# A change to a kernel

A Trainium2 kernel in raw Bass. Each change is traced through the code before it is run; then its result is given, and at the end why.

## The inputs

The reference program's inputs, by name, type and shape:

~~~text
L0_attn_x: float32 [8, 1024, 256]
L0_attn_Wq: float32 [256, 256]
L0_attn_Wk: float32 [256, 256]
L0_attn_Wv: float32 [256, 256]
L0_attn_Wo: float32 [256, 256]
L0_attn_Wa: float32 [256, 16]
L0_attn_ba: float32 [16]
L0_attn_Wb: float32 [256, 16]
L0_attn_bb: float32 [16]
L0_attn_Wgd: float32 [256, 128]
L0_attn_Wgu: float32 [128, 256]
L0_attn_rms_w: float32 [16, 16]
L0_attn_qcw: float32 [256, 4]
L0_attn_qcb: float32 [256]
L0_attn_kcw: float32 [256, 4]
L0_attn_kcb: float32 [256]
L0_attn_vcw: float32 [256, 4]
L0_attn_vcb: float32 [256]
L0_ffn_gate_w: float32 [256, 8]
L0_ffn_w1: float32 [8, 256, 512]
L0_ffn_b1: float32 [8, 512]
L0_ffn_ln1_g: float32 [8, 512]
L0_ffn_ln1_b: float32 [8, 512]
L0_ffn_w2: float32 [8, 512, 256]
L0_ffn_b2: float32 [8, 256]
L0_ffn_ln_g: float32 [256]
L0_ffn_ln_b: float32 [256]
~~~

## The kernel

This version passes the check below. Parts that the changes do not touch are left out, as marked.

~~~python
from contextlib import ExitStack
import concourse.bass as bass
from concourse import mybir
F32 = mybir.dt.float32
F16 = mybir.dt.float16
I32 = mybir.dt.int32
ALU = mybir.AluOpType
ACT = mybir.ActivationFunctionType
AX = mybir.AxisListType.X
P = 128
B, T, D = 8, 1024, 256
H, DH = 16, 16
E, HID = 8, 512
TB = 128
NB = T // TB
KC = D // P
MC = HID // P
TAPS = 4
HALO = TAPS - 1
GRP = 3 * KC
HB = B // 2
HT = HB * TB
NG = NB * B
NTOK = NG * P
ROWS = 512
TILES = 2 * NTOK // ROWS + E - 1
SLOTS = TILES * ROWS
XW = D + 1
BIG = 32768.0
RING = 4
UNITS = 2 * GRP + 2 + 2 + 4
STORED = UNITS - 2
CH = 4
NCH = TB // CH
PAIRS = CH * (CH - 1) // 2
PAIRD = PAIRS + CH
MID = 16
LN_EPS = 1e-5
RMS_EPS = 1e-6
NORM_MIN = 1e-12
MAGIC = float(0x5F3759DF)
def bass_delta_moe(nc, x, wqkv, cw, wab, wgd, wgu, wo, gate, w1, w2, b2, rows, cols, out):
    ctx = ExitStack()
    with ctx:
        def sb(name, shape, dt=F32):
            return ctx.enter_context(nc.sbuf_tensor(name, shape, dt))
        def ps(name, shape, dt=F32):
            return ctx.enter_context(nc.psum_tensor(name, shape, dt))
        def sem(name):
            return ctx.enter_context(nc.semaphore(name))
        def dram(name, shape, dt=F32):
            return nc.dram_tensor(name, shape, dt, kind="Internal").ap()
# ... lines 53 to 59 left out
        ys_dram = dram("ys_scratch", (SLOTS, D))
# ... lines 61 to 67 left out
        tri = sb("tri", [P, P])
        ones = sb("ones", [P, P])
        ones16 = sb("ones16", [2, P], F16)
        over_hid = sb("over_hid", [P, P])
        below = sb("below", [P, E, E])
        minus_half = sb("minus_half", [P, 1])
        CONSTS = (1.5, -1.0)
        consts = sb("consts", [P, len(CONSTS)])
        seg = sb("seg", [P, E, NG])
        thr = sb("thr", [P, NTOK // ROWS])
        kio = sb("kio", [P, TILES])
        WPW = KC * TAPS * 3 * D
# ... lines 80 to 92 left out
        NCOL = cols.shape[1]
# ... lines 94 to 97 left out
        ECOL = 3 * MC
        expert_cols = cols_sb[:, GRP + 3:GRP + 3 + E * ECOL].rearrange("p (e n m) -> p e n m", e=E, n=3)
        b1_col = expert_cols[:, :, 2, :]
        b1_mean = sb("b1_mean", [P, E])
        b1_ctr = sb("b1_ctr", [P, E, MC])
        w_mean = sb("w_mean", [P, E * KC])
        x_in = sb("x_in", [P, RING, D])
        xn_row = sb("xn_row", [P, RING, D])
        xhl = sb("xhl", [P, RING, 2 * D], F16)
        junk = sb("junk", [P, 2, HID])
        stat = sb("stat", [P, RING, 6])
        rowpair = sb("rowpair", [P, RING, 2, XW])
        xT_flat = sb("xT", [P, 2 * 2 * KC * B * (HALO + TB)], F16)
# ... lines 111 to 114 left out
        logits = sb("logits", [P, NG, E])
        og = sb("og", [P, KC, B * TB])
        og_parts = og[:, :, :].rearrange("p k c -> p (k c)").rearrange("p (n c) -> p n c", n=4)
        shifted = og_parts[:, 0, :].rearrange("p (g e) -> p g e", e=E)
        expd = og_parts[:, 1, :].rearrange("p (g e) -> p g e", e=E)
# ... lines 120 to 126 left out
        nt_e = sb("nt_e", [P, E])
        bt_e = sb("bt_e", [P, E])
        end_e = sb("end_e", [P, E])
        small_cmp = sb("small_cmp", [P, 2, TILES * E])
        etile_f = sb("etile_f", [P, TILES])
        etile = sb("etile", [P, TILES], I32)
        posf = sb("posf", [P, 2, NG])
        posi = sb("posi", [P, 2, NG], I32)
# ... lines 135 to 139 left out
        qg = sb("qg", [P, NCH, CH, DH])
# ... lines 141 to 144 left out
        CSQ = CH * DH * DH
        prod_w = tmp[:, 0:CSQ]
        prod_q = tmp[:, CSQ:2 * CSQ]
        outer = tmp[:, 2 * CSQ:3 * CSQ]
        oj = kg
        o_out = qg[:, :, :, :].rearrange("p n c i -> p (n c i)").rearrange("p (j t) -> p j t", j=DH)
        norm2 = sb("norm2", [P, 2, TB])
        nsq = sb("nsq", [P, 2, TB])
        rinv = sb("rinv", [P, 2, TB])
# ... lines 154 to 163 left out
        HG = NG // 4
# ... lines 165 to 170 left out
        XTW = 2 * 2 * KC * ROWS
# ... lines 172 to 182 left out
        act_sb = passing[:, 2 * HID:2 * HID + 2 * MC * 2 * P].rearrange("p (a m t) -> p a m t", a=2, m=MC)
        y_sb = sb("y_sb", [P, 2, 2, D])
        fstat = sb("fstat", [P, RING, 6])
        s_sb = sb("s_sb", [P, 2, D])
        oT_v = wp_flat[:, 0:2 * KC * B * TB].bitcast(F32).rearrange("p (g b t) -> p g b t", g=KC, b=B)
        x_ps = ps("x_ps", [P, 2, 2, HT], F16)
        h_ps = ps("h_ps", [P, 2, HT])
        t_ps = ps("t_ps", [P, MC, 2 * P])
        y_ps = ps("y_ps", [P, 2, D])
        l_ps = ps("l_ps", [P, HT])
        def unit_ps(i):
            return h_ps[:, i, :] if i < 2 else t_ps[:, 2 * (i - 2):2 * (i - 1), :].rearrange("p a b -> p (a b)")
# ... lines 195 to 202 left out
        gmax gexp dgate sel_ready pre_full ddisp pos_ready et_ready
        pair_in0 pair_in1 pair_in2 pair_in3 pair_w scat0 scat1 scat2 scat3
        xe_in0 xe_in1 w1_e0 w1_e1 w2_e0 w2_e1 x_tr x_ev wt_done h_full sq_done var_done r_done t_done t_tr g_done y_full y_ev y_out0 y_out1
        fx_in0 fx_in1 fx_in2 fx_in3 ga0 ga1 ga2 ga3 f_add f_acc fsum fneg fctr fsum2 fvar frstd z_norm fmul z_ready z_silu
        z_out0 z_out1 z_out2 z_out3
        og_in oT_in og_done s_full s_free ax_in0 ax_in1 ax_in2 ax_in3 a_mul res_done out0 out1 out2 out3""".split()
        s = {n: sem(n) for n in names}
        def ring(name, n=RING):
            return [s[f"{name}{i}"] for i in range(n)]
        x_in_s, xn_out_s, xh_out_s, stage_out_s = ring("x_in"), ring("xn_out"), ring("xh_out"), ring("stage_out")
        pair_in_s, scat_s, fx_in_s, ga_s = ring("pair_in"), ring("scat"), ring("fx_in"), ring("ga")
        z_out_s, ax_in_s, out_s = ring("z_out"), ring("ax_in"), ring("out")
        w1_raw_s, xe_in_s, w1_e_s, w2_e_s, y_out_s = ring("w1_raw", 2), ring("xe_in", 2), ring("w1_e", 2), ring("w2_e", 2), ring("y_out", 2)
        N_CONST = 13 + len(CONSTS)
        N_IN = 9
        N_STORE = NB * STORED
        def stage_index(tau, w):
            return tau * STORED + (w if w < 2 * GRP else w - 2)
# ... lines 221 to 228 left out
        y_flat = y_sb[:, :, :, :].rearrange("p a c d -> p (a c d)")
        brow16 = og_parts[0:E, 0:2, :].rearrange("p a c -> p (a c)")[:, 0:HID + D].bitcast(F16).rearrange("p (h c) -> p h c", h=2)
        w1_raw = y_flat.rearrange("p (s h) -> p s h", s=2)
        w1_ctr = s_sb[:, :, :].rearrange("p s d -> p (s d)")
        w1_parts = work[:, 0:KC * HID].bitcast(F16).rearrange("p (h k c) -> p h k c", h=2, k=KC)
        zeros = pair_flat[:, 0:MC * XW].rearrange("p (c w) -> p c w", c=MC)
        block = ctx.enter_context(nc.Block())
        def tile_of(dram_, n):
            tau, b = n // B, n % B
            return dram_[b, tau * TB:(tau + 1) * TB, :]
        @block.sync
        def _(sp):
# ... lines 241 to 267 left out
            def row_step(n):
                sl = n % RING
                sp.wait_ge(s["xn_ready"], n + 1)
                if n + RING < NG:
                    sp.dma_start(x_in[:, sl, :], tile_of(x, n + RING)).then_inc(x_in_s[sl], 16)
                sp.dma_start(xn_dram[n], xn_row[:, sl, :]).then_inc(xn_out_s[sl], 16)
                sp.wait_ge(s["xlo_ready"], n + 1)
                sp.dma_start(xh_dram[n], xhl[:, sl, :].bitcast(F32)).then_inc(xh_out_s[sl], 16)
# ... lines 276 to 295 left out
            def stage_total(slot, upto):
                n = 0
                for i in range(slot, upto, RING):
                    w = i % STORED
                    n += 32 if 2 * GRP <= w < 2 * GRP + 2 else 16
                return n
            def load_heads(tau):
                for sl in range(RING):
                    sp.wait_ge(stage_out_s[sl], stage_total(sl, (tau + 1) * STORED))
                if tau >= 1:
                    sp.wait_ge(s["heads_free"], tau)
                for src, dst in ((1, 0), (0, 1), (2, 2)):
                    sp.dma_start(kqv[:, dst, :, :].rearrange("p d t -> p (d t)"),
                                 qkv_dram[tau, src].rearrange("b (h d) t -> (b h) (d t)", h=H)).then_inc(s["heads_in"], 16)
                for which, dst in ((0, decay[:, :]), (1, beta[:, :])):
                    sp.dma_start(dst, ab_dram[tau, which].rearrange("b h t -> (b h) t")).then_inc(s["heads_in"], 16)
            def store_o(tau):
                sp.wait_ge(s["o_ready"], tau + 1)
                sp.dma_start(o_dram[tau].rearrange("b (h j) t -> (b h) (j t)", h=H),
                             o_out.rearrange("p j t -> p (j t)")).then_inc(s["o_out"], 16)
            for n in range(4):
                row_step(n)
            for n in range(4, B):
                row_step(n)
            for tau in range(NB):
                for w in range(UNITS):
# ... lines 322 to 327 left out
                    if tau in (1, 2):
                        k0 = ((tau - 1) * UNITS + w)
                        if k0 < TILES:
                            sp.dma_start(xs_dram.rearrange("(k c p) w -> k p c w", c=MC, p=P)[k0], zeros).then_inc(s["zero_out"], 16)
                if tau == 0:
                    load_heads(0)
                if tau == 2:
                    load_heads(1)
            store_o(0)
            load_heads(2)
            sp.wait_ge(s["zero_out"], TILES * 16)
            for sl in range(RING):
                sp.wait_ge(xh_out_s[sl], NG // RING * 16)
                sp.wait_ge(xn_out_s[sl], NG // RING * 16)
            def pair_load(g):
                sl = g % RING
                if g >= RING:
                    sp.wait_ge(scat_s[sl], g // RING * 32)
                for a in range(2):
                    sp.dma_start(rowpair[:, sl, a, 0:D], xh_dram[g]).then_inc(pair_in_s[sl], 16)
            for g in range(NG):
                pair_load(g)
# ... lines 350 to 357 left out
            def load_rows(k):
                sl = k % 2
                if k >= 2:
                    sp.wait_ge(s["x_tr"], 2 * (k - 1))
                    sp.wait_ge(s["wt_done"], k - 1)
                sp.dma_start(x_e[:, sl, :, :], xs_dram.rearrange("(k c p) w -> k p c w", c=MC, p=P)[k]).then_inc(xe_in_s[sl], 16)
# ... lines 364 to 379 left out
            def store_y(u):
                sp.wait_ge(s["y_ev"], 2 * u + 2)
                sp.dma_start(ys_view[u], y_sb[:, u % 2, :, :]).then_inc(y_out_s[u % 2], 16)
            for k in range(2):
                load_rows(k)
                load_w1(k)
            for k in range(TILES):
# ... lines 387 to 391 left out
                store_y(2 * k + 1)
                if k == 0:
                    load_heads(3)
                if k == 11:
                    store_o(2)
                    load_heads(4)
                if k == 30:
                    store_o(3)
                    load_heads(5)
            def xn_load(g):
                sl = g % RING
                if g >= RING:
                    sp.wait_ge(s["z_silu"], g - RING + 1)
                sp.dma_start(x_in[:, sl, :], xn_dram[g]).then_inc(fx_in_s[sl], 16)
            for g in range(RING):
                xn_load(g)
            for g in range(NG):
                if g == NG - 12:
                    store_o(4)
                    load_heads(6)
                sp.wait_ge(s["z_silu"], g + 1)
                sp.dma_start(z_dram[g], xhl[:, g % RING, :].bitcast(F32)).then_inc(z_out_s[g % RING], 16)
                if g + RING < NG:
# ... lines 415 to 417 left out
            def res_load(g):
                sl = g % RING
                if g >= RING:
                    sp.wait_ge(s["res_done"], g - RING + 1)
                sp.dma_start(x_in[:, sl, :], tile_of(x, g)).then_inc(ax_in_s[sl], 16)
                sp.dma_start(xn_row[:, sl, :], z_dram[g]).then_inc(ax_in_s[sl], 16)
            for g in range(RING):
                res_load(g)
            for tau in range(NB):
# ... lines 427 to 438 left out
                for b in range(B):
                    n = tau * B + b
                    sp.wait_ge(s["res_done"], n + 1)
                    sp.dma_start(tile_of(out, n), rowpair[:, n % RING, 0, 0:D]).then_inc(out_s[n % RING], 16)
                    if n + RING < NG:
                        res_load(n + RING)
# ... lines 445 to 447 left out
        def _(pe):
            def split3(out_, w_hi, w_lo, x_hi, x_lo, n, of):
                parts = ((w_hi, x_hi), (w_hi, x_lo), (w_lo, x_hi))
                for i, (a_, b_) in enumerate(parts):
                    last = nc.tensor.matmul(out_, a_, b_, start=(n == 0 and i == 0), stop=(n == of - 1 and i == 2))
                return last
            pe.wait_ge(s["const_ready"], N_CONST)
            pe.wait_ge(s["w_in"], N_IN * 16)
            nc.tensor.matmul(l_ps[:, 0:E * MC].rearrange("p (e m) -> p e m", m=MC), over_hid[:, :], b1_col,
                             start=True, stop=True).then_inc(s["b1_ps"], 1)
            pe.wait_ge(s["setup_done"], 1)
            pe.wait_ge(s["b1_ready"], 1)
            def transposes(n):
                sl = n % RING
                pe.wait_ge(s["xlo_ready"], n + 1)
                if n >= 2:
                    pe.wait_ge(s["tr_free"], n - 1)
                for h in range(2):
                    for k in range(KC):
                        last = nc.tensor.transpose(xtr_ps[:, n % 2, h, k, :], xhl[:, sl, h * D + k * P:h * D + (k + 1) * P], ident16[:, :])
                last.then_inc(s["tr_full"], 1)
            def xpart(tau, h, k, half):
                return xT[:, tau % 2, h, k, half * HB:(half + 1) * HB, HALO:]
# ... lines 471 to 549 left out
            def turn(u):
                if u >= 1:
                    pe.wait_ge(s["g_done"], MC * u)
                for c in range(2):
                    pe.wait_ge(s["t_done"], 2 * u + c + 1)
                    for m in range(MC):
                        last = nc.tensor.transpose(t_ps[:, m, c * P:(c + 1) * P], t_sb[:, c, m * P:(m + 1) * P], ident[:, :])
                        if c == 1:
                            last.then_inc(s["t_tr"], 1)
                        elif m == MC - 1:
                            last.then_inc(s["t_tr"], 1)
# ... lines 561 to 594 left out
        def _(act):
            A = nc.scalar.activation
# ... lines 597 to 612 left out
            def norm(n):
                sl = n % RING
                act.wait_ge(s["xpow"], n + 1)
                if n >= RING:
                    act.wait_ge(xn_out_s[sl], n // RING * 16)
                    act.wait_ge(xh_out_s[sl], n // RING * 16)
                    act.wait_ge(s["tr_full"], n - RING + 1)
                A(xn_row[:, sl, :], x_in[:, sl, :], ACT.Copy, scale=stat[:, sl, 4:5]).then_inc(s["xn_ready"], 1)
                act.wait_ge(s["xn_ready"], n + 1)
                A(xhl[:, sl, 0:D], xn_row[:, sl, :], ACT.Copy).then_inc(s["xhi_ready"], 1)
            def columns(n):
                tau, b = n // B, n % B
                act.wait_ge(s["tr_full"], n + 1)
                if tau >= 2 and b == 0:
                    act.wait_ge(s["u_full"], (tau - 1) * UNITS - 4)
                    act.wait_ge(s["halo_done"], tau)
                A(xT[:, tau % 2, :, :, b, HALO:].rearrange("p h k t -> p (h k) t"),
                  xtr_ps[:, n % 2, :, :, :].rearrange("p h k t -> p (h k) t"), ACT.Copy).then_inc(s["tr_free"], 1)
# ... lines 631 to 652 left out
            def stage_total(slot, upto):
                n = 0
                for i in range(slot, upto, RING):
                    w = i % STORED
                    n += 32 if 2 * GRP <= w < 2 * GRP + 2 else 16
                return n
# ... lines 659 to 682 left out
            def rows_ev(k):
                sl = k % 2
                act.wait_ge(xe_in_s[sl], 16 * (k // 2 + 1))
                if k >= 2:
                    act.wait_ge(s["y_ev"], 4 * (k - 1))
                A(w_slot[:, sl, :], x_e[:, sl, :, D:D + 1].rearrange("p c w -> p (c w)"), ACT.Copy).then_inc(s["wt_done"], 1)
                for j in range(KC):
                    act.wait_ge(s["x_tr"], 2 * k + j + 1)
                    if k >= 2:
                        act.wait_ge(s["h_full"], 4 * (k - 1))
                    A(xt_e[:, sl, j, :, :].rearrange("p h r -> p (h r)"), x_ps[:, j, :, :].rearrange("p h r -> p (h r)"),
                      ACT.Copy).then_inc(s["x_ev"], 1)
# ... lines 695 to 707 left out
            def gelu(u):
                k = u // 2
                sl = k % 2
                if u % 2 == 0:
                    act.wait_ge(w2_e_s[sl], 48 * (k // 2 + 1))
                if u >= 2:
                    act.wait_ge(s["y_full"], 2 * (u - 1))
                for m in range(MC):
                    act.wait_ge(s["t_tr"], 5 * u + (m // 2) * 2 + 3)
                    A(act_sb[:, u % 2, m, :], t_ps[:, m, :], ACT.Gelu, bias=ecol_sb[:, sl, 1, m:m + 1],
                      scale=ecol_sb[:, sl, 0, m:m + 1]).then_inc(s["g_done"], 1)
            def out_ev(u):
                k, hf = u // 2, u % 2
                if u >= 2:
                    act.wait_ge(y_out_s[u % 2], 16 * (u // 2))
                for c in range(2):
                    act.wait_ge(s["y_full"], 2 * u + 2)
                    A(y_sb[:, u % 2, c, :], y_ps[:, c, :], ACT.Copy, scale=w_slot[:, k % 2, 2 * hf + c:2 * hf + c + 1]).then_inc(s["y_ev"], 1)
# ... lines 726 to 740 left out
            def fstats(g):
                sl = g % RING
                st = fstat[:, sl, :]
                act.wait_ge(s["f_acc"], g + 1)
                A(junk[:, 0, 0:D], x_in[:, sl, :], ACT.Identity, accum_out=st[:, 0:1]).then_inc(s["fsum"], 1)
                act.wait_ge(s["fsum"], g + 1)
                A(st[:, 1:2], st[:, 0:1], ACT.Copy, scale=-1.0 / D).then_inc(s["fneg"], 1)
                act.wait_ge(s["fneg"], g + 1)
                A(x_in[:, sl, :], x_in[:, sl, :], ACT.Identity, bias=st[:, 1:2]).then_inc(s["fctr"], 1)
                act.wait_ge(s["fctr"], g + 1)
                A(junk[:, 0, 0:D], x_in[:, sl, :], ACT.Square, accum_out=st[:, 2:3]).then_inc(s["fsum2"], 1)
                act.wait_ge(s["fsum2"], g + 1)
                A(st[:, 3:4], st[:, 2:3], ACT.Copy, scale=1.0 / D, bias=LN_EPS).then_inc(s["fvar"], 1)
            def fscale(g):
                sl = g % RING
                act.wait_ge(s["frstd"], g + 1)
                A(x_in[:, sl, :], x_in[:, sl, :], ACT.Copy, scale=fstat[:, sl, 4:5]).then_inc(s["z_norm"], 1)
            def fsilu(g):
                sl = g % RING
                act.wait_ge(s["z_ready"], g + 1)
                if g >= RING:
                    act.wait_ge(z_out_s[sl], g // RING * 16)
                A(xhl[:, sl, :].bitcast(F32), x_in[:, sl, :], ACT.Silu).then_inc(s["z_silu"], 1)
# ... lines 764 to 770 left out
            for n in range(NG):
                act.wait_ge(s["s_full"], n + 1)
                if n >= 2:
                    act.wait_ge(s["a_mul"], n - 1)
                A(s_sb[:, n % 2, :], so_ps[n % 2], ACT.Copy).then_inc(s["s_free"], 1)
        @block.gpsimd
        def _(pool):
            G = nc.gpsimd
            G.memset(ident[:, :], 0.0).then_inc(s["const_ready"], 1)
            G.memset(tri[:, :], 1.0).then_inc(s["const_ready"], 1)
            G.memset(below[:, :, :], 1.0).then_inc(s["const_ready"], 1)
            G.memset(seg[:, :, :], 1.0).then_inc(s["const_ready"], 1)
            pool.wait_ge(s["const_ready"], 4)
            G.affine_select(out=ident[:, :], in_=ident[:, :], compare_op=ALU.not_equal, fill=1.0, base=0,
                            pattern=[[-1, P]], channel_multiplier=1).then_inc(s["const_ready"], 1)
            G.affine_select(out=tri[:, :], in_=tri[:, :], compare_op=ALU.is_gt, fill=0.0, base=0,
                            pattern=[[1, P]], channel_multiplier=-1).then_inc(s["const_ready"], 1)
            G.affine_select(out=below[:, :, :], in_=below[:, :, :], compare_op=ALU.is_gt, fill=0.0, base=0,
                            pattern=[[1, E], [-1, E]], channel_multiplier=0).then_inc(s["const_ready"], 1)
            G.memset(seg[:, :, 0:1], 0.0).then_inc(s["const_ready"], 1)
            G.memset(over_hid[:, :], 1.0 / HID).then_inc(s["const_ready"], 1)
            G.memset(ones[:, :], 1.0).then_inc(s["const_ready"], 1)
            G.memset(ones16[:, :], 1.0).then_inc(s["const_ready"], 1)
            G.memset(minus_half[:, :], -0.5).then_inc(s["const_ready"], 1)
            for n_, v_ in enumerate(CONSTS):
                G.memset(consts[:, n_:n_ + 1], v_).then_inc(s["const_ready"], 1)
            pool.wait_ge(s["const_ready"], 5)
            G.tensor_copy(ident16[:, :], ident[:, :]).then_inc(s["const_ready"], 1)
            pool.wait_ge(s["w_in"], N_IN * 16)
            n = 0
            def split(hi, lo, full):
                nonlocal n
                G.tensor_copy(hi, full).then_inc(s["wsplit"], 1)
                pool.wait_ge(s["wsplit"], n + 1)
                G.tensor_tensor(lo, full, hi, ALU.subtract).then_inc(s["wsplit"], 1)
                n += 2
# ... lines 807 to 831 left out
            def halo(tau):
                par = tau % 2
                if tau > 0:
                    pool.wait_ge(s["tr_free"], tau * B)
                if tau >= 2:
                    pool.wait_ge(s["u_full"], (tau - 1) * UNITS - 4)
                G.tensor_copy(xT[:, par, :, :, :, 0:HALO].rearrange("p h k b t -> p (h k b) t"),
                              xT[:, 1 - par, :, :, :, TB:].rearrange("p h k b t -> p (h k b) t")).then_inc(s["halo_done"], 1)
            def rstd_of(n):
                sl = n % RING
                pool.wait_ge(s["xstat"], n + 1)
                G.tensor_tensor(stat[:, sl, 4:5], stat[:, sl, 3:4], minus_half[:, 0:1], ALU.pow).then_inc(s["xpow"], 1)
            def low(n):
                sl = n % RING
                pool.wait_ge(s["xhi_ready"], n + 1)
                G.tensor_tensor(xhl[:, sl, D:2 * D], xn_row[:, sl, :], xhl[:, sl, 0:D], ALU.subtract).then_inc(s["xlo_ready"], 1)
# ... lines 848 to 864 left out
            for g in range(NG):
# ... lines 866 to 869 left out
                for a in range(2):
                    G.tensor_copy(rowpair[:, sl, a, D:D + 1], wsel[:, a, g:g + 1]).then_inc(s["pair_w"], 1)
                pool.wait_ge(s["pair_w"], 2 * g + 2)
                for a in range(2):
                    G.indirect_dma_start(xs_dram, bass.IndirectOffsetOnAxis(posi[:, a, g:g + 1], 0), rowpair[:, sl, a, :],
                                         None).then_inc(scat_s[sl], 16)
            for q in range(4 * TILES):
                c = slice(q % 8, q % 8 + 1)
                pool.wait_ge(s["sq_done"], q + 1)
                if q >= 8:
                    pool.wait_ge(s["t_done"], q - 7)
                G.tensor_scalar(svar[:, c], ssq[:, c], 1.0 / HID, LN_EPS, ALU.mult, ALU.add).then_inc(s["var_done"], 1)
                pool.wait_ge(s["var_done"], q + 1)
                G.tensor_tensor(srstd[:, c], svar[:, c], minus_half[:, 0:1], ALU.pow).then_inc(s["r_done"], 1)
            for q in range(2):
                pool.wait_ge(y_out_s[q], TILES * 16)
            def gather(g):
                sl = g % RING
                if g >= RING:
                    pool.wait_ge(s["f_acc"], g - RING + 1)
                for a in range(2):
                    G.indirect_dma_start(rowpair[:, sl, a, 0:D], None, ys_dram,
                                         bass.IndirectOffsetOnAxis(posi[:, a, g:g + 1], 0)).then_inc(ga_s[sl], 16)
            def add_up(g):
                sl = g % RING
                pool.wait_ge(ga_s[sl], 32 * (g // RING + 1))
                pool.wait_ge(fx_in_s[sl], 16 * (g // RING + 1))
                G.tensor_tensor(x_in[:, sl, :], x_in[:, sl, :], rowpair[:, sl, 0, 0:D], ALU.add).then_inc(s["f_add"], 1)
                pool.wait_ge(s["f_add"], g + 1)
                G.tensor_tensor(x_in[:, sl, :], x_in[:, sl, :], rowpair[:, sl, 1, 0:D], ALU.add).then_inc(s["f_acc"], 1)
            def frstd(g):
                sl = g % RING
                pool.wait_ge(s["fvar"], g + 1)
                G.tensor_tensor(fstat[:, sl, 4:5], fstat[:, sl, 3:4], minus_half[:, 0:1], ALU.pow).then_inc(s["frstd"], 1)
            def affine(g):
                sl = g % RING
                pool.wait_ge(s["z_norm"], g + 1)
                G.tensor_tensor(x_in[:, sl, :], x_in[:, sl, :], rows_sb[:, 0, :], ALU.mult).then_inc(s["fmul"], 1)
                pool.wait_ge(s["fmul"], g + 1)
                G.tensor_tensor(x_in[:, sl, :], x_in[:, sl, :], rows_sb[:, 1, :], ALU.add).then_inc(s["z_ready"], 1)
            for g in range(3):
                gather(g)
            add_up(0)
            for i in range(NG + 1):
                if i + 3 < NG:
                    gather(i + 3)
                if i + 1 < NG:
                    add_up(i + 1)
                if i < NG:
                    frstd(i)
                if i >= 1:
                    affine(i - 1)
            for n in range(NG):
                tau, b = n // B, n % B
                sl = n % RING
                if b == 0:
# ... lines 926 to 932 left out
                pool.wait_ge(s["s_free"], n + 1)
                G.tensor_tensor(xn_row[:, sl, :], xn_row[:, sl, :], s_sb[:, n % 2, :], ALU.mult).then_inc(s["a_mul"], 1)
                pool.wait_ge(s["a_mul"], n + 1)
                if n >= RING:
                    pool.wait_ge(out_s[sl], n // RING * 16)
                G.tensor_tensor(rowpair[:, sl, 0, 0:D], xn_row[:, sl, :], x_in[:, sl, :], ALU.add).then_inc(s["res_done"], 1)
        @block.vector
        def _(dve):
            V = nc.vector
            d = [0]
            def setup(ins):
                ins.then_inc(s["dsetup"], 1)
                d[0] += 1
                dve.wait_ge(s["dsetup"], d[0])
            dve.wait_ge(s["w_in"], N_IN * 16)
            dve.wait_ge(s["b1_ps"], 1)
            setup(V.tensor_reduce(b1_mean[:, :], l_ps[:, 0:E * MC].rearrange("p (e m) -> p e m", m=MC), AX, ALU.add))
            V.tensor_tensor(b1_ctr[:, :, :], b1_col,
                            b1_mean[:, :].rearrange("p (e o) -> p e o", o=1).broadcast_to([P, E, MC]),
                            ALU.subtract).then_inc(s["b1_ready"], 1)
            for e in range(E):
                for k in range(KC):
                    c = e * KC + k
                    dve.wait_ge(w1_raw_s[k], (e + 1) * 16)
                    setup(V.tensor_reduce(w_mean[:, c:c + 1], w1_raw[:, k, :], AX, ALU.add))
                    setup(V.tensor_scalar(w_mean[:, c:c + 1], w_mean[:, c:c + 1], 1.0 / HID, None, ALU.mult))
                    V.tensor_scalar(w1_ctr, w1_raw[:, k, :], w_mean[:, c:c + 1], None, ALU.subtract).then_inc(s["w1_free"], 1)
                    dve.wait_ge(s["w1_free"], c + 1)
                    if e:
                        dve.wait_ge(s["w1_out"], (e + 1) * 16)
                    setup(V.tensor_copy(w1_parts[:, 0, k, :], w1_ctr))
                    if k == KC - 1:
# ... lines 965 to 973 left out
            def go(ins):
                ins.then_inc(s["dgate"], 1)
                gn[0] += 1
                dve.wait_ge(s["dgate"], gn[0])
            def last_of(ap, n):
                shape = list(ap.shape) + [n]
                return ap.rearrange("p a (b o) -> p a b o", o=1).broadcast_to(shape) if len(ap.shape) == 3 else \
                    ap.rearrange("p (a o) -> p a o", o=1).broadcast_to(shape)
            def gating(hf):
# ... lines 983 to 995 left out
                go(V.tensor_scalar(sl_, sl_, 1.5, None, ALU.is_lt))
                dve.wait_ge(s["gexp"], hf + 1)
                go(V.tensor_tensor(ex, sl_, ex, ALU.mult))
                go(V.tensor_reduce(cs, ex, AX, ALU.add))
                go(V.reciprocal(cs, cs))
                go(V.tensor_tensor(comb[:, r, :], ex, last_of(cs, E), ALU.mult))
            def flat(ap):
                return ap.rearrange("p a b -> p (a b)")
            def dispatch():
                V.tensor_copy(csum[:, 0:1], csum[:, 0:1]).then_inc(s["sel_ready"], 1)
                dve.wait_ge(s["pre_full"], 1)
                go(V.tensor_copy(tot[:, :, :], y_ps[:, :, :].rearrange("p a (g e) -> p e (a g)", e=E)))
                go(V.tensor_tensor_scan(flat(cum[:, :, :]), flat(seg[:, :, :]), flat(tot[:, :, :]), 0.0, ALU.mult, ALU.add))
                go(V.tensor_copy(n_e[:, :], cum[:, :, NG - 1:NG].rearrange("p e o -> p (e o)")))
                go(V.tensor_tensor(cum[:, :, :], cum[:, :, :], tot[:, :, :], ALU.subtract))
                NT = NTOK // ROWS
                c1 = small_cmp[:, 0, 0:E * NT].rearrange("p (e k) -> p e k", k=NT)
                go(V.tensor_tensor(c1, last_of(n_e[:, :], NT), thr[:, :].rearrange("p (o k) -> p o k", o=1).broadcast_to([P, E, NT]), ALU.is_gt))
                go(V.tensor_reduce(nt_e[:, :], c1, AX, ALU.add))
                c2 = small_cmp[:, 1, 0:E * E].rearrange("p (e f) -> p e f", f=E)
                go(V.tensor_tensor(c2, below[:, :, :], nt_e[:, :].rearrange("p (o f) -> p o f", o=1).broadcast_to([P, E, E]), ALU.mult))
                go(V.tensor_reduce(bt_e[:, :], c2, AX, ALU.add))
                go(V.tensor_tensor(end_e[:, :], bt_e[:, :], nt_e[:, :], ALU.add))
                c3 = small_cmp[:, 0, :].rearrange("p (k e) -> p k e", e=E)
                go(V.tensor_tensor(c3, last_of(kio[:, :], E), end_e[:, :].rearrange("p (o e) -> p o e", o=1).broadcast_to([P, TILES, E]), ALU.is_ge))
                go(V.tensor_reduce(etile_f[:, :], c3, AX, ALU.add))
                go(V.tensor_scalar(etile_f[:, :], etile_f[:, :], float(E - 1), None, ALU.min))
                V.tensor_copy(etile[:, :], etile_f[:, :]).then_inc(s["et_ready"], 1)
                go(V.tensor_scalar(bt_e[:, :], bt_e[:, :], float(ROWS), None, ALU.mult))
                go(V.tensor_tensor(cum[:, :, :], cum[:, :, :], last_of(bt_e[:, :], NG), ALU.add))
                pos = shifted
                go(V.tensor_tensor(pos[:, :, :], l_ps[:, :].rearrange("p (g e) -> p g e", e=E), cum[:, :, :].rearrange("p e g -> p g e"), ALU.add))
                hit = expd
                for a in range(2):
                    off, op, back = ((-BIG, ALU.min, BIG), (1.0, ALU.max, -1.0))[a]
                    go(V.scalar_tensor_tensor(out=flat(hit[:, :, :]), in0=flat(pos[:, :, :]), scalar=off, in1=flat(sel[:, :, :]), op0=ALU.add, op1=ALU.mult))
                    go(V.tensor_reduce(posf[:, a, :], hit[:, :, :], AX, op))
                    go(V.tensor_scalar(posf[:, a, :], posf[:, a, :], back, None, ALU.add))
                    go(V.tensor_tensor(hit[:, :, :], pos[:, :, :], last_of(posf[:, a, :], E), ALU.is_equal))
                    go(V.tensor_tensor(hit[:, :, :], hit[:, :, :], comb[:, :, :], ALU.mult))
                    go(V.tensor_reduce(wsel[:, a, :], hit[:, :, :], AX, ALU.add))
                V.tensor_copy(posi[:, :, :], posf[:, :, :]).then_inc(s["pos_ready"], 1)
            pn = [0]
            def pre(ins):
                ins.then_inc(s["prepared"], 1)
                pn[0] += 1
                return pn[0]
            def pre_done(k_):
                dve.wait_ge(s["prepared"], k_)
            def sum_rows(buf, rows_, cols_, out_):
                r = rows_
                while r > 1:
                    r //= 2
                    lo = buf[:, 0:r * cols_]
                    k_ = pre(V.tensor_tensor(out_ if r == 1 else lo, lo, buf[:, r * cols_:2 * r * cols_], ALU.add))
                    pre_done(k_)
            def newton(r_, sq_, x_):
                pre_done(pre(V.tensor_scalar(r_.bitcast(I32), x_.bitcast(I32), -0.5, MAGIC, ALU.mult, ALU.add)))
                for _ in range(3):
                    pre_done(pre(V.scalar_tensor_tensor(out=sq_, in0=r_, scalar=-0.5, in1=r_, op0=ALU.mult, op1=ALU.mult)))
                    pre_done(pre(V.tensor_tensor(sq_, sq_, x_, ALU.mult)))
                    pre_done(pre(V.scalar_tensor_tensor(out=r_, in0=sq_, scalar=1.5, in1=r_, op0=ALU.add, op1=ALU.mult)))
            def bc_mid(ap, n):
                return ap.rearrange("p a (o b) -> p a o b", o=1).broadcast_to([P, ap.shape[1], n, ap.shape[2]])
            wu_flat = wu[:, :, :, :].rearrange("p n c x -> p (n c x)")
            def prepare(tau):
# ... lines 1062 to 1111 left out
                def over_d(ap):
                    return ap.rearrange("p (o n) c -> p o n c", o=1).broadcast_to([P, DH, NCH, CH])
                pre(V.tensor_tensor(wu[:, :, :, 0:DH].rearrange("p n c i -> p i n c"), kc, over_d(wb[:, :, :]), ALU.mult))
                pre(V.tensor_tensor(wu[:, :, :, DH:].rearrange("p n c i -> p i n c"), v_.rearrange("p d (n c) -> p d n c", c=CH),
                                    over_d(bet), ALU.mult))
                pre_done(k7)
                pre(V.tensor_tensor(kg.rearrange("p n i c -> p i n c"), kc, over_d(sk[:, :, :]), ALU.mult))
                if tau > 0:
                    dve.wait_ge(s["o_out"], tau * 16)
                pre(V.tensor_tensor(qg[:, :, :, :].rearrange("p n c i -> p i n c"), qc, over_d(gq[:, :, :]), ALU.mult))
                pre_done(pn[0])
                V.tensor_copy(delta[:, 0:1], delta[:, 0:1]).then_inc(s["heads_free"], 1)
# ... lines 1124 to 1135 left out
            def step(ins):
                ins.then_inc(s["chain"], 1)
                cn[0] += 1
                return cn[0]
            def chain_done(k_):
                dve.wait_ge(s["chain"], k_)
# ... lines 1142 to 1144 left out
            JCI = [P, DH, CH, DH]
            JIC = [P, DH, DH, CH]
            def reduce_q(n):
                return step(V.tensor_reduce(oj[:, n, :, :], pq, AX, ALU.add))
# ... lines 1149 to 1170 left out
            def finish(tau):
# ... lines 1172 to 1187 left out
                    pre_done(pre(V.tensor_tensor(o_, sq[:, :, 0:r, :], sq[:, :, r:2 * r, :], ALU.add)))
                pre_done(pre(V.tensor_scalar(ms, ms, 1.0 / DH, RMS_EPS, ALU.mult, ALU.add)))
                newton(rinv[:, 0, :], nsq[:, 0, :], ms)
                V.tensor_tensor(o_out.rearrange("p j (n c) -> p n j c", c=CH), oj,
                                bc_mid(rinv[:, 0, :].rearrange("p (n c) -> p n c", c=CH), DH), ALU.mult).then_inc(s["o_ready"], 1)
                dve.wait_ge(s["o_ready"], tau + 1)
            setup(V.memset(fm[:, :, 0:CH], 1.0))
            setup(V.memset(sk[:, :, CH - 1:CH], 1.0))
            setup(V.memset(delta[:, 0:1], 0.0))
            for tau in range(NB):
                prepare(tau)
                for n in range(NCH):
                    chunk(tau, n)
                    if tau == 1 and n == MID:
                        dve.wait_ge(s["lg_free"], NB)
                        for hf in range(4):
                            gating(hf)
                        dispatch()
                finish(tau)
def kernel(**inputs):
# ... lines 1208 to 1212 left out
    def by_partition(v, chunks):
        return v.reshape(chunks, P).T
# ... lines 1215 to 1231 left out
    for name, v in arrays.items():
        v = np.ascontiguousarray(v)
        maps[f"in_{name}"] = v
        args.append(nc.dram_tensor(f"in_{name}", v.shape, mybir.dt.from_np(v.dtype), kind="ExternalInput").ap())
    out = nc.dram_tensor("out_0", f["x"].shape, F32, kind="ExternalOutput").ap()
# ... lines 1237 to 1240 left out
~~~

## The check

Each version is built for the chip and then run in the instruction-level simulator with its race detector on. The run must end, and the outputs must be finite and agree with the reference within bounds. A version can fail by a data race, a semaphore race, a deadlock, NaN or inf, wrong values, a read of memory that it has not written, or a refusal by the build. The simulator fills memory that was never written with NaN and refuses most reads of bytes that still belong to an earlier tile.

## Change 1, to the kernel above

~~~diff
--- before.py
+++ after.py
@@ -68,12 +68,10 @@
         tri = sb("tri", [P, P])
         ones = sb("ones", [P, P])
         ones16 = sb("ones16", [2, P], F16)
-        over_hid = sb("over_hid", [P, P])
         below = sb("below", [P, E, E])
         minus_half = sb("minus_half", [P, 1])
         CONSTS = (1.5, -1.0)
         consts = sb("consts", [P, len(CONSTS)])
-        seg = sb("seg", [P, E, NG])
         thr = sb("thr", [P, NTOK // ROWS])
         kio = sb("kio", [P, TILES])
         WPW = KC * TAPS * 3 * D
@@ -104,7 +102,7 @@
         x_in = sb("x_in", [P, RING, D])
         xn_row = sb("xn_row", [P, RING, D])
         xhl = sb("xhl", [P, RING, 2 * D], F16)
-        junk = sb("junk", [P, 2, HID])
+        junk = sb("junk", [P, 2, HID], F16)
         stat = sb("stat", [P, RING, 6])
         rowpair = sb("rowpair", [P, RING, 2, XW])
         xT_flat = sb("xT", [P, 2 * 2 * KC * B * (HALO + TB)], F16)
@@ -127,7 +125,8 @@
         nt_e = sb("nt_e", [P, E])
         bt_e = sb("bt_e", [P, E])
         end_e = sb("end_e", [P, E])
-        small_cmp = sb("small_cmp", [P, 2, TILES * E])
+        seg = expd.rearrange("p g e -> p (g e)").rearrange("p (e g) -> p e g", e=E)
+        cmp_k = logits[:, :, :].rearrange("p g e -> p (g e)")
         etile_f = sb("etile_f", [P, TILES])
         etile = sb("etile", [P, TILES], I32)
         posf = sb("posf", [P, 2, NG])
@@ -147,7 +146,7 @@
         prod_q = tmp[:, CSQ:2 * CSQ]
         outer = tmp[:, 2 * CSQ:3 * CSQ]
         oj = kg
-        o_out = qg[:, :, :, :].rearrange("p n c i -> p (n c i)").rearrange("p (j t) -> p j t", j=DH)
+        o_out = sb("o_out", [P, DH, TB])
         norm2 = sb("norm2", [P, 2, TB])
         nsq = sb("nsq", [P, 2, TB])
         rinv = sb("rinv", [P, 2, TB])
@@ -183,7 +182,7 @@
         act_sb = passing[:, 2 * HID:2 * HID + 2 * MC * 2 * P].rearrange("p (a m t) -> p a m t", a=2, m=MC)
         y_sb = sb("y_sb", [P, 2, 2, D])
         fstat = sb("fstat", [P, RING, 6])
-        s_sb = sb("s_sb", [P, 2, D])
+        s_sb = y_sb[:, 0, :, :]
         oT_v = wp_flat[:, 0:2 * KC * B * TB].bitcast(F32).rearrange("p (g b t) -> p g b t", g=KC, b=B)
         x_ps = ps("x_ps", [P, 2, 2, HT], F16)
         h_ps = ps("h_ps", [P, 2, HT])
@@ -203,7 +202,7 @@
         gmax gexp dgate sel_ready pre_full ddisp pos_ready et_ready
         pair_in0 pair_in1 pair_in2 pair_in3 pair_w scat0 scat1 scat2 scat3
         xe_in0 xe_in1 w1_e0 w1_e1 w2_e0 w2_e1 x_tr x_ev wt_done h_full sq_done var_done r_done t_done t_tr g_done y_full y_ev y_out0 y_out1
-        fx_in0 fx_in1 fx_in2 fx_in3 ga0 ga1 ga2 ga3 f_add f_acc fsum fneg fctr fsum2 fvar frstd z_norm fmul z_ready z_silu
+        fx_in0 fx_in1 fx_in2 fx_in3 ga0 ga1 ga2 ga3 fsum fneg fctr fsum2 fvar frstd z_norm fmul z_ready z_silu
         z_out0 z_out1 z_out2 z_out3
         og_in oT_in og_done s_full s_free ax_in0 ax_in1 ax_in2 ax_in3 a_mul res_done out0 out1 out2 out3""".split()
         s = {n: sem(n) for n in names}
@@ -213,7 +212,7 @@
         pair_in_s, scat_s, fx_in_s, ga_s = ring("pair_in"), ring("scat"), ring("fx_in"), ring("ga")
         z_out_s, ax_in_s, out_s = ring("z_out"), ring("ax_in"), ring("out")
         w1_raw_s, xe_in_s, w1_e_s, w2_e_s, y_out_s = ring("w1_raw", 2), ring("xe_in", 2), ring("w1_e", 2), ring("w2_e", 2), ring("y_out", 2)
-        N_CONST = 13 + len(CONSTS)
+        N_CONST = 10 + len(CONSTS)
         N_IN = 9
         N_STORE = NB * STORED
         def stage_index(tau, w):
@@ -229,7 +228,7 @@
         y_flat = y_sb[:, :, :, :].rearrange("p a c d -> p (a c d)")
         brow16 = og_parts[0:E, 0:2, :].rearrange("p a c -> p (a c)")[:, 0:HID + D].bitcast(F16).rearrange("p (h c) -> p h c", h=2)
         w1_raw = y_flat.rearrange("p (s h) -> p s h", s=2)
-        w1_ctr = s_sb[:, :, :].rearrange("p s d -> p (s d)")
+        w1_ctr = og_parts[:, 3, :]
         w1_parts = work[:, 0:KC * HID].bitcast(F16).rearrange("p (h k c) -> p h k c", h=2, k=KC)
         zeros = pair_flat[:, 0:MC * XW].rearrange("p (c w) -> p c w", c=MC)
         block = ctx.enter_context(nc.Block())
@@ -312,7 +311,7 @@
             def store_o(tau):
                 sp.wait_ge(s["o_ready"], tau + 1)
                 sp.dma_start(o_dram[tau].rearrange("b (h j) t -> (b h) (j t)", h=H),
-                             o_out.rearrange("p j t -> p (j t)")).then_inc(s["o_out"], 16)
+                             o_out[:, :, :].rearrange("p j t -> p (j t)")).then_inc(s["o_out"], 16)
             for n in range(4):
                 row_step(n)
             for n in range(4, B):
@@ -333,8 +332,10 @@
                     load_heads(0)
                 if tau == 2:
                     load_heads(1)
-            store_o(0)
-            load_heads(2)
+                if tau == 5:
+                    store_o(0)
+                if tau == 6:
+                    load_heads(2)
             sp.wait_ge(s["zero_out"], TILES * 16)
             for sl in range(RING):
                 sp.wait_ge(xh_out_s[sl], NG // RING * 16)
@@ -392,11 +393,13 @@
                 store_y(2 * k + 1)
                 if k == 0:
                     load_heads(3)
+                if k == 9:
+                    store_o(2)
                 if k == 11:
-                    store_o(2)
                     load_heads(4)
-                if k == 30:
+                if k == 28:
                     store_o(3)
+                if k == 31:
                     load_heads(5)
             def xn_load(g):
                 sl = g % RING
@@ -406,8 +409,9 @@
             for g in range(RING):
                 xn_load(g)
             for g in range(NG):
-                if g == NG - 12:
+                if g == NG // 2 - 8:
                     store_o(4)
+                if g == NG // 2 + 4:
                     load_heads(6)
                 sp.wait_ge(s["z_silu"], g + 1)
                 sp.dma_start(z_dram[g], xhl[:, g % RING, :].bitcast(F32)).then_inc(z_out_s[g % RING], 16)
@@ -453,7 +457,7 @@
                 return last
             pe.wait_ge(s["const_ready"], N_CONST)
             pe.wait_ge(s["w_in"], N_IN * 16)
-            nc.tensor.matmul(l_ps[:, 0:E * MC].rearrange("p (e m) -> p e m", m=MC), over_hid[:, :], b1_col,
+            nc.tensor.matmul(l_ps[:, 0:E * MC].rearrange("p (e m) -> p e m", m=MC), ones[:, :], b1_col,
                              start=True, stop=True).then_inc(s["b1_ps"], 1)
             pe.wait_ge(s["setup_done"], 1)
             pe.wait_ge(s["b1_ready"], 1)
@@ -741,7 +745,7 @@
             def fstats(g):
                 sl = g % RING
                 st = fstat[:, sl, :]
-                act.wait_ge(s["f_acc"], g + 1)
+                act.wait_ge(ga_s[sl], 32 * (g // RING + 1))
                 A(junk[:, 0, 0:D], x_in[:, sl, :], ACT.Identity, accum_out=st[:, 0:1]).then_inc(s["fsum"], 1)
                 act.wait_ge(s["fsum"], g + 1)
                 A(st[:, 1:2], st[:, 0:1], ACT.Copy, scale=-1.0 / D).then_inc(s["fneg"], 1)
@@ -779,22 +783,19 @@
             G.memset(ident[:, :], 0.0).then_inc(s["const_ready"], 1)
             G.memset(tri[:, :], 1.0).then_inc(s["const_ready"], 1)
             G.memset(below[:, :, :], 1.0).then_inc(s["const_ready"], 1)
-            G.memset(seg[:, :, :], 1.0).then_inc(s["const_ready"], 1)
-            pool.wait_ge(s["const_ready"], 4)
+            pool.wait_ge(s["const_ready"], 3)
             G.affine_select(out=ident[:, :], in_=ident[:, :], compare_op=ALU.not_equal, fill=1.0, base=0,
                             pattern=[[-1, P]], channel_multiplier=1).then_inc(s["const_ready"], 1)
             G.affine_select(out=tri[:, :], in_=tri[:, :], compare_op=ALU.is_gt, fill=0.0, base=0,
                             pattern=[[1, P]], channel_multiplier=-1).then_inc(s["const_ready"], 1)
             G.affine_select(out=below[:, :, :], in_=below[:, :, :], compare_op=ALU.is_gt, fill=0.0, base=0,
                             pattern=[[1, E], [-1, E]], channel_multiplier=0).then_inc(s["const_ready"], 1)
-            G.memset(seg[:, :, 0:1], 0.0).then_inc(s["const_ready"], 1)
-            G.memset(over_hid[:, :], 1.0 / HID).then_inc(s["const_ready"], 1)
             G.memset(ones[:, :], 1.0).then_inc(s["const_ready"], 1)
             G.memset(ones16[:, :], 1.0).then_inc(s["const_ready"], 1)
             G.memset(minus_half[:, :], -0.5).then_inc(s["const_ready"], 1)
             for n_, v_ in enumerate(CONSTS):
                 G.memset(consts[:, n_:n_ + 1], v_).then_inc(s["const_ready"], 1)
-            pool.wait_ge(s["const_ready"], 5)
+            pool.wait_ge(s["const_ready"], 4)
             G.tensor_copy(ident16[:, :], ident[:, :]).then_inc(s["const_ready"], 1)
             pool.wait_ge(s["w_in"], N_IN * 16)
             n = 0
@@ -883,20 +884,14 @@
                 G.tensor_tensor(srstd[:, c], svar[:, c], minus_half[:, 0:1], ALU.pow).then_inc(s["r_done"], 1)
             for q in range(2):
                 pool.wait_ge(y_out_s[q], TILES * 16)
-            def gather(g):
+            def gather(g, a):
                 sl = g % RING
-                if g >= RING:
-                    pool.wait_ge(s["f_acc"], g - RING + 1)
-                for a in range(2):
-                    G.indirect_dma_start(rowpair[:, sl, a, 0:D], None, ys_dram,
-                                         bass.IndirectOffsetOnAxis(posi[:, a, g:g + 1], 0)).then_inc(ga_s[sl], 16)
-            def add_up(g):
-                sl = g % RING
-                pool.wait_ge(ga_s[sl], 32 * (g // RING + 1))
-                pool.wait_ge(fx_in_s[sl], 16 * (g // RING + 1))
-                G.tensor_tensor(x_in[:, sl, :], x_in[:, sl, :], rowpair[:, sl, 0, 0:D], ALU.add).then_inc(s["f_add"], 1)
-                pool.wait_ge(s["f_add"], g + 1)
-                G.tensor_tensor(x_in[:, sl, :], x_in[:, sl, :], rowpair[:, sl, 1, 0:D], ALU.add).then_inc(s["f_acc"], 1)
+                if a == 0:
+                    pool.wait_ge(fx_in_s[sl], 16 * (g // RING + 1))
+                else:
+                    pool.wait_ge(ga_s[sl], 32 * (g // RING) + 16)
+                G.indirect_dma_start(x_in[:, sl, :], None, ys_dram, bass.IndirectOffsetOnAxis(posi[:, a, g:g + 1], 0),
+                                     compute_op=ALU.add).then_inc(ga_s[sl], 16)
             def frstd(g):
                 sl = g % RING
                 pool.wait_ge(s["fvar"], g + 1)
@@ -908,17 +903,18 @@
                 pool.wait_ge(s["fmul"], g + 1)
                 G.tensor_tensor(x_in[:, sl, :], x_in[:, sl, :], rows_sb[:, 1, :], ALU.add).then_inc(s["z_ready"], 1)
             for g in range(3):
-                gather(g)
-            add_up(0)
+                gather(g, 0)
+            for g in range(2):
+                gather(g, 1)
             for i in range(NG + 1):
-                if i + 3 < NG:
-                    gather(i + 3)
-                if i + 1 < NG:
-                    add_up(i + 1)
                 if i < NG:
                     frstd(i)
                 if i >= 1:
                     affine(i - 1)
+                if 1 <= i and i + 2 < NG:
+                    gather(i + 2, 0)
+                if 1 <= i and i + 1 < NG:
+                    gather(i + 1, 1)
             for n in range(NG):
                 tau, b = n // B, n % B
                 sl = n % RING
@@ -947,6 +943,7 @@
             dve.wait_ge(s["w_in"], N_IN * 16)
             dve.wait_ge(s["b1_ps"], 1)
             setup(V.tensor_reduce(b1_mean[:, :], l_ps[:, 0:E * MC].rearrange("p (e m) -> p e m", m=MC), AX, ALU.add))
+            setup(V.tensor_scalar(b1_mean[:, :], b1_mean[:, :], 1.0 / HID, None, ALU.mult))
             V.tensor_tensor(b1_ctr[:, :, :], b1_col,
                             b1_mean[:, :].rearrange("p (e o) -> p e o", o=1).broadcast_to([P, E, MC]),
                             ALU.subtract).then_inc(s["b1_ready"], 1)
@@ -1003,20 +1000,22 @@
                 return ap.rearrange("p a b -> p (a b)")
             def dispatch():
                 V.tensor_copy(csum[:, 0:1], csum[:, 0:1]).then_inc(s["sel_ready"], 1)
+                go(V.memset(seg[:, :, :], 1.0))
+                go(V.memset(seg[:, :, 0:1], 0.0))
                 dve.wait_ge(s["pre_full"], 1)
                 go(V.tensor_copy(tot[:, :, :], y_ps[:, :, :].rearrange("p a (g e) -> p e (a g)", e=E)))
                 go(V.tensor_tensor_scan(flat(cum[:, :, :]), flat(seg[:, :, :]), flat(tot[:, :, :]), 0.0, ALU.mult, ALU.add))
                 go(V.tensor_copy(n_e[:, :], cum[:, :, NG - 1:NG].rearrange("p e o -> p (e o)")))
                 go(V.tensor_tensor(cum[:, :, :], cum[:, :, :], tot[:, :, :], ALU.subtract))
                 NT = NTOK // ROWS
-                c1 = small_cmp[:, 0, 0:E * NT].rearrange("p (e k) -> p e k", k=NT)
+                c1 = cmp_k[:, 0:E * NT].rearrange("p (e k) -> p e k", k=NT)
                 go(V.tensor_tensor(c1, last_of(n_e[:, :], NT), thr[:, :].rearrange("p (o k) -> p o k", o=1).broadcast_to([P, E, NT]), ALU.is_gt))
                 go(V.tensor_reduce(nt_e[:, :], c1, AX, ALU.add))
-                c2 = small_cmp[:, 1, 0:E * E].rearrange("p (e f) -> p e f", f=E)
+                c2 = cmp_k[:, E * NT:E * NT + E * E].rearrange("p (e f) -> p e f", f=E)
                 go(V.tensor_tensor(c2, below[:, :, :], nt_e[:, :].rearrange("p (o f) -> p o f", o=1).broadcast_to([P, E, E]), ALU.mult))
                 go(V.tensor_reduce(bt_e[:, :], c2, AX, ALU.add))
                 go(V.tensor_tensor(end_e[:, :], bt_e[:, :], nt_e[:, :], ALU.add))
-                c3 = small_cmp[:, 0, :].rearrange("p (k e) -> p k e", e=E)
+                c3 = cmp_k[:, E * NT + E * E:E * NT + E * E + TILES * E].rearrange("p (k e) -> p k e", e=E)
                 go(V.tensor_tensor(c3, last_of(kio[:, :], E), end_e[:, :].rearrange("p (o e) -> p o e", o=1).broadcast_to([P, TILES, E]), ALU.is_ge))
                 go(V.tensor_reduce(etile_f[:, :], c3, AX, ALU.add))
                 go(V.tensor_scalar(etile_f[:, :], etile_f[:, :], float(E - 1), None, ALU.min))
@@ -1116,8 +1115,6 @@
                                     over_d(bet), ALU.mult))
                 pre_done(k7)
                 pre(V.tensor_tensor(kg.rearrange("p n i c -> p i n c"), kc, over_d(sk[:, :, :]), ALU.mult))
-                if tau > 0:
-                    dve.wait_ge(s["o_out"], tau * 16)
                 pre(V.tensor_tensor(qg[:, :, :, :].rearrange("p n c i -> p i n c"), qc, over_d(gq[:, :, :]), ALU.mult))
                 pre_done(pn[0])
                 V.tensor_copy(delta[:, 0:1], delta[:, 0:1]).then_inc(s["heads_free"], 1)
@@ -1188,7 +1185,9 @@
                     pre_done(pre(V.tensor_tensor(o_, sq[:, :, 0:r, :], sq[:, :, r:2 * r, :], ALU.add)))
                 pre_done(pre(V.tensor_scalar(ms, ms, 1.0 / DH, RMS_EPS, ALU.mult, ALU.add)))
                 newton(rinv[:, 0, :], nsq[:, 0, :], ms)
-                V.tensor_tensor(o_out.rearrange("p j (n c) -> p n j c", c=CH), oj,
+                if tau > 0:
+                    dve.wait_ge(s["o_out"], tau * 16)
+                V.tensor_tensor(o_out[:, :, :].rearrange("p j (n c) -> p n j c", c=CH), oj,
                                 bc_mid(rinv[:, 0, :].rearrange("p (n c) -> p n c", c=CH), DH), ALU.mult).then_inc(s["o_ready"], 1)
                 dve.wait_ge(s["o_ready"], tau + 1)
             setup(V.memset(fm[:, :, 0:CH], 1.0))
~~~

### Trace

1. Hunks in order.
- `over_hid`, `seg` and `small_cmp` go. `seg` becomes a view of `expd`, and `cmp_k` a flat view of `logits`.
- `junk` becomes F16. `o_out` gets its own [P, 16, 128] F32. `s_sb` becomes `y_sb[:, 0]`, and `w1_ctr` becomes `og_parts[:, 3, :]`.
- Semaphores `f_add` and `f_acc` go; N_CONST is 10 + 2.
- The `store_o`/`load_heads` calls on SP move.
- PE's b1 matmul uses `ones`, and DVE adds a scale by 1/HID.
- ACT's `fstats` waits on `ga_s`.
- Pool loses three const memsets; gathers now accumulate into `x_in`, split by `a`, in a new order.
- DVE's `dispatch` memsets `seg`. The `o_out` wait moves from `prepare` to `finish`.

2. Constants. Increments are now 3 memsets, 3 affine_selects, then ones, ones16 and minus_half, 2 consts and ident16: 3+3+3+2+1 = 12 = N_CONST. The first wait of 3 covers ident, tri and below. `pool.wait_ge(const_ready, 4)` before the ident16 copy was 5 with four memsets in front; it is still the memsets plus the ident select, which is the fourth increment. Counts agree.

3. b1 mean. `ones` gives the partition sum, the reduce sums over m (MC=4), and 1/512 is applied in place after a `setup` wait. `b1_ctr` is issued after the second `setup` wait. Same value, ordered. PE waits for all constants before reading `ones`.

4. Space per partition: removed 512 + 2048 + 2496 + 2048 (junk half) + 2048 (s_sb) = 9152 bytes; added 8192. The total shrinks by 960.

5. `cmp_k` has 64*8 = 512 columns. NT = 16, so c1 is 0:128, c2 is 128:192, and c3 is 192:192+312 = 504. It fits with no overlap. Are logits still needed? `dispatch` follows the four `gating` calls, each of which waits for `gexp`; the printed part of `dispatch` reads comb, sel, tot, cum and l_ps, not logits. Whether `sel` or `comb` lies in `logits` is in left-out lines.

6. `seg` in `expd`. Expd's last reader is `go(comb = ex * ...)`, which is waited. Then `go(memset 1)` and `go(memset of column 0 to 0)` are each waited, and the scan reads it. The first `hit` write comes after further `go` steps. The view is (e g) over 512 contiguous elements, matching cum's shape [P,8,64]. The scan resets at each g=0 as before. `cum` and `tot` placement is unprinted (cum is read for `pos` just before the first `hit` write; tot is not live then). Could tot sit in part 1? The left-out declarations decide that; nothing printed suggests it.

7. `w1_ctr` in og part 3: 512 floats = HID. `brow16` uses columns 0:768 of parts 0 and 1, so it is disjoint. Gating comes later on the same DVE after `setup` waits. Lines 965-973 hold the remaining readers and are unseen.

8. `s_sb` in `y_sb[:, 0]`: shape [P,2,D]. Do stores of y still read it? Pool waits `y_out_s[q] >= TILES*16` for both halves, then issues gathers; ACT's `fstats` waits on those, and ACT's final loop follows. Setup's `w1_raw` also uses y_sb but is long finished. The a_mul wait keeps the two-deep ring.

9. `junk` F16: ACT writes Identity and Square results of x_in, and the accumulator goes to F32 `st`. The Trainium skill says the accumulator output adds the fp32 results, so the narrow junk does not round the sums. Overflow would need a magnitude above about 256 in the centred value; inputs of normal size do not reach it. ACT `squares` and `stats` are unseen.

10. Gather chain, slot 0. g=0: `gather(0,0)` waits fx_in0 >= 16, adds in place, and ga0 goes to 16. `gather(0,1)` waits for ga0 >= 16, then ga0 goes to 32. `fstats(0)` waits for 32. Is the accumulate legal? The skill's DMA page gives accumulate to GpSimd's SWDGE only, and asks that an earlier access of the same bytes be waited on; both waits are there. Dtypes are F32 on both sides. For g=4, `gather(4,0)` waits fx_in0 >= 32, whose `xn_load(4)` waits z_silu >= 1, so ACT had passed ga0 >= 32. The two DMAs sharing ga0 are never in flight together, so no wait can be met by a mixture. Last: g=63 waits fx_in3 >= 256, then ga3 >= 496, then 512.

11. Can Pool's order deadlock? Prologue: a=0 for 0,1,2 and a=1 for 0,1. i=0: frstd(0). i=1: frstd(1), affine(0), gather(3,0), gather(2,1). i=2: frstd(2) has its gather issued; affine(1); gather(4,0) needs z_silu 1, i.e. fsilu(0), whose z_ready came at i=1. In general step i needs fsilu(i-2) before fstats(i+1) is enabled. That is one step tighter than the old order, where `add_up(i+1)` needed fsilu(i-3). ACT's interleaving is in lines 764-770. Orders such as fstats(j), fscale(j-1), fsilu(j-2), or fstats(j+1), fscale(j), fsilu(j-1), both place fsilu(i-2) before fstats(i+1). i=61 issues (63,0) and i=62 issues (63,1); i=63 runs frstd(63) and i=64 affine(63). All groups are covered.

12. `rowpair` no longer takes gathers. Its next writer is Pool's final add, after the y_out waits. Those lie behind the expert phase, which reads what the scatters wrote; that is no weaker than the old gather's first write.

13. `o_out` ring. finish(0) writes; store_o(0) at tau==5 waits o_ready 1; finish(1) waits o_out 16. `prepare(1)` writes `qg`, which no DMA reads now. Each finish(tau) waits for 16*tau, and it is the only printed writer.

14. load_heads(2) at tau==6 waits heads_free 2 = prepare(1), which precedes the lg_free wait at chunk 16, so SP is not held by its own later stores. store_o(2) at k=9 waits for finish(2), which needs store_o(1) (left out, previously before load_heads(3)). load_heads(4) at 11 needs prepare(3). store_o(3) at 28 needs finish(3), and load_heads(5) at 31 < 39 needs prepare(4). store_o(4) at g=24 needs heads 4; load_heads(6) at g=36 needs prepare(5), after finish(4), which waits for store_o(3). No cycle. At tau==6 the stage waits look back to tau 2, already issued.

15. Weighing. No printed line gives a fault. The riskiest new access is the in-place accumulate into `x_in`, closed by `pool.wait_ge(ga_s[sl], 32 * (g // RING) + 16)` and the fx_in wait. Residual risk lies in left-out aliases (`sel`, `tot`, part 3 of og), scratch in `finish`, and ACT's order. The forecast is a pass.

Verdict before the run: it passes the check (chance of passing: 79 in 100).

### Result

The version passed the check. It also gave the right result on a Trainium2 chip.

## Why change 1 passed

A near version deadlocked:

~~~text
DeadlockException: Deadlock detected!
simulate(): machine quiescent with 25 timeline(s) still parked — deadlock:
  core 0 I-11357: parked on SemWait { wait: SyncWait { sync_type: semaphore, id: 110, ant_name: Some("b1_ready"), wait_mode: sem_ge_imm, wait_value: Some(1), wait_reg: None }, receive_overhead_ns: 4 }
  core 0 I-16855: parked on SemWait { wait: SyncWait { sync_type: semaphore, id: 133, ant_name: Some("xstat"), wait_mode: sem_ge_imm, wait_value: Some(1), wait_reg: None }, receive_overhead_ns: 35 }
[cut]
~~~

From that version to this one:

~~~diff
--- before.py
+++ after.py
@@ -213,5 +213,5 @@
         z_out_s, ax_in_s, out_s = ring("z_out"), ring("ax_in"), ring("out")
         w1_raw_s, xe_in_s, w1_e_s, w2_e_s, y_out_s = ring("w1_raw", 2), ring("xe_in", 2), ring("w1_e", 2), ring("w2_e", 2), ring("y_out", 2)
-        N_CONST = 11 + len(CONSTS)
+        N_CONST = 10 + len(CONSTS)
         N_IN = 9
         N_STORE = NB * STORED
~~~

The count of constants had to follow the edit. The change drops three Pool increments on `const_ready`: the two `seg` memsets and the `over_hid` memset. What remains is three memsets, three `affine_select`s, `ones`, `ones16`, `minus_half`, two `consts` and `ident16`: 12. `N_CONST = 10 + len(CONSTS)` is 12, so `pe.wait_ge(s["const_ready"], N_CONST)` is met exactly when the last one lands. Before the change it was 15 against 13 + 2.

The near version differs only in `11 + len(CONSTS)`, which is 13. The printed increments stop at 12, so PE stays at that wait and never issues the matmul that increments `b1_ps`. DVE waits for `b1_ps` before the subtraction that increments `b1_ready`, and the message shows a wait for `b1_ready` to reach 1. The parked `xstat` wait is likely Pool's in `rstd_of`; its producer is not printed. The message's visible part does not show `const_ready`, so naming that wait as the root rests on the code and the one differing line.

The rule comes from the code: a greater-or-equal wait must not ask for more increments than are ever made. The other risky access, the accumulating gather into `x_in`, is kept right by the `fx_in_s` wait and by `pool.wait_ge(ga_s[sl], 32 * (g // RING) + 16)`, which is the semaphore wait that the Trainium skill's DMA page asks for beside an accumulate.

The trace in hindsight. Step 2 decided the point that the near version breaks: its recount gives 12 increments against 12. Step 10 closed the accumulating gather, with 256, 496 and 512 for g = 63, all correct. Step 11 rested on a guess at ACT's left-out order, and steps 5, 6, 7 and 9 left aliases, readers or the unseen `squares` and `stats` open. Step 14 relied on a left-out `store_o(1)`. The pass settles that none of these broke the checked run, and the chip result shows the right output there.

To carry over. When an edit adds or removes instructions that increment a shared setup semaphore, recount every remaining increment and compare the sum with each wait on it, the named total and the intermediate values alike.
